# Loading of the replicated X0 rows (`rep`) for groups after the first: DRAM load plus on-chip copies

A Trainium2 kernel in raw Bass, reviewed for correctness before it was run.

## The reference

~~~python
import numpy as np
import jax
import jax.numpy as jnp
def _softmax(x, axis=-1):
    return jax.nn.softmax(x, axis=axis)
def _gelu(x):
    return jax.nn.gelu(x, approximate=True)
def _silu(x):
    return jax.nn.silu(x)
def _sigmoid(x):
    return jax.nn.sigmoid(x)
def _layernorm(x, axis=-1, eps=1e-05):
    m = jnp.mean(x, axis=axis, keepdims=True)
    v = jnp.var(x, axis=axis, keepdims=True)
    return (x - m) / jnp.sqrt(v + eps)
def _scatter_add(tgt, idx, src, axis=0):
    return tgt.at[idx].add(src)
def _segment_sum(src, seg, n):
    return jax.ops.segment_sum(src, seg, n)
kernel_name = 'mk_dlrm_tower_d1_rec_r8_05922e'
def setup_inputs(seed: int=0):
    np.random.seed(seed)
    _w = jnp.asarray
    def _rec_inputs():
        import jax
        import jax.numpy as jnp
        _tk = jax.random.key(seed)
        dense_ctx = jax.random.normal(jax.random.fold_in(_tk, 190), (512, 16), jnp.float32)
        ids = jnp.stack([jax.random.randint(jax.random.fold_in(_tk, 200 + f), (512,), 0, v, jnp.int32) for f, v in enumerate([125000, 125000, 125000, 12500, 12500, 12500, 125000, 12500, 125000, 12500, 1250, 12500, 125000, 1000, 12500, 125000, 12500, 125000, 125000, 125000, 125000, 125000, 125000, 125000, 1250, 1000, 1250, 1000, 1000, 12500, 12500, 1000, 1000, 1000, 1250, 1000, 1000, 1000, 12500])], axis=1)
        tbl_0 = 0.05 * jax.random.normal(jax.random.fold_in(_tk, 500 + 0), (125000, 16), jnp.float32)
        tbl_1 = 0.05 * jax.random.normal(jax.random.fold_in(_tk, 500 + 1), (125000, 16), jnp.float32)
        tbl_2 = 0.05 * jax.random.normal(jax.random.fold_in(_tk, 500 + 2), (125000, 16), jnp.float32)
        tbl_3 = 0.05 * jax.random.normal(jax.random.fold_in(_tk, 500 + 3), (12500, 16), jnp.float32)
        tbl_4 = 0.05 * jax.random.normal(jax.random.fold_in(_tk, 500 + 4), (12500, 16), jnp.float32)
        tbl_5 = 0.05 * jax.random.normal(jax.random.fold_in(_tk, 500 + 5), (12500, 16), jnp.float32)
        tbl_6 = 0.05 * jax.random.normal(jax.random.fold_in(_tk, 500 + 6), (125000, 16), jnp.float32)
        tbl_7 = 0.05 * jax.random.normal(jax.random.fold_in(_tk, 500 + 7), (12500, 16), jnp.float32)
        tbl_8 = 0.05 * jax.random.normal(jax.random.fold_in(_tk, 500 + 8), (125000, 16), jnp.float32)
        tbl_9 = 0.05 * jax.random.normal(jax.random.fold_in(_tk, 500 + 9), (12500, 16), jnp.float32)
        tbl_10 = 0.05 * jax.random.normal(jax.random.fold_in(_tk, 500 + 10), (1250, 16), jnp.float32)
        tbl_11 = 0.05 * jax.random.normal(jax.random.fold_in(_tk, 500 + 11), (12500, 16), jnp.float32)
        tbl_12 = 0.05 * jax.random.normal(jax.random.fold_in(_tk, 500 + 12), (125000, 16), jnp.float32)
        tbl_13 = 0.05 * jax.random.normal(jax.random.fold_in(_tk, 500 + 13), (1000, 16), jnp.float32)
        tbl_14 = 0.05 * jax.random.normal(jax.random.fold_in(_tk, 500 + 14), (12500, 16), jnp.float32)
        tbl_15 = 0.05 * jax.random.normal(jax.random.fold_in(_tk, 500 + 15), (125000, 16), jnp.float32)
        tbl_16 = 0.05 * jax.random.normal(jax.random.fold_in(_tk, 500 + 16), (12500, 16), jnp.float32)
        tbl_17 = 0.05 * jax.random.normal(jax.random.fold_in(_tk, 500 + 17), (125000, 16), jnp.float32)
        tbl_18 = 0.05 * jax.random.normal(jax.random.fold_in(_tk, 500 + 18), (125000, 16), jnp.float32)
        tbl_19 = 0.05 * jax.random.normal(jax.random.fold_in(_tk, 500 + 19), (125000, 16), jnp.float32)
        tbl_20 = 0.05 * jax.random.normal(jax.random.fold_in(_tk, 500 + 20), (125000, 16), jnp.float32)
        tbl_21 = 0.05 * jax.random.normal(jax.random.fold_in(_tk, 500 + 21), (125000, 16), jnp.float32)
        tbl_22 = 0.05 * jax.random.normal(jax.random.fold_in(_tk, 500 + 22), (125000, 16), jnp.float32)
        tbl_23 = 0.05 * jax.random.normal(jax.random.fold_in(_tk, 500 + 23), (125000, 16), jnp.float32)
        tbl_24 = 0.05 * jax.random.normal(jax.random.fold_in(_tk, 500 + 24), (1250, 16), jnp.float32)
        tbl_25 = 0.05 * jax.random.normal(jax.random.fold_in(_tk, 500 + 25), (1000, 16), jnp.float32)
        tbl_26 = 0.05 * jax.random.normal(jax.random.fold_in(_tk, 500 + 26), (1250, 16), jnp.float32)
        tbl_27 = 0.05 * jax.random.normal(jax.random.fold_in(_tk, 500 + 27), (1000, 16), jnp.float32)
        tbl_28 = 0.05 * jax.random.normal(jax.random.fold_in(_tk, 500 + 28), (1000, 16), jnp.float32)
        tbl_29 = 0.05 * jax.random.normal(jax.random.fold_in(_tk, 500 + 29), (12500, 16), jnp.float32)
        tbl_30 = 0.05 * jax.random.normal(jax.random.fold_in(_tk, 500 + 30), (12500, 16), jnp.float32)
        tbl_31 = 0.05 * jax.random.normal(jax.random.fold_in(_tk, 500 + 31), (1000, 16), jnp.float32)
        tbl_32 = 0.05 * jax.random.normal(jax.random.fold_in(_tk, 500 + 32), (1000, 16), jnp.float32)
        tbl_33 = 0.05 * jax.random.normal(jax.random.fold_in(_tk, 500 + 33), (1000, 16), jnp.float32)
        tbl_34 = 0.05 * jax.random.normal(jax.random.fold_in(_tk, 500 + 34), (1250, 16), jnp.float32)
        tbl_35 = 0.05 * jax.random.normal(jax.random.fold_in(_tk, 500 + 35), (1000, 16), jnp.float32)
        tbl_36 = 0.05 * jax.random.normal(jax.random.fold_in(_tk, 500 + 36), (1000, 16), jnp.float32)
        tbl_37 = 0.05 * jax.random.normal(jax.random.fold_in(_tk, 500 + 37), (1000, 16), jnp.float32)
        tbl_38 = 0.05 * jax.random.normal(jax.random.fold_in(_tk, 500 + 38), (12500, 16), jnp.float32)
        _rk = jax.random.fold_in(_tk, 7)
        W_top1 = 0.05 * jax.random.normal(jax.random.fold_in(_tk, 801), (400, 512), jnp.float32)
        W_top2 = 0.0441942 * jax.random.normal(jax.random.fold_in(_tk, 802), (512, 256), jnp.float32)
        W_top3 = 0.0625 * jax.random.normal(jax.random.fold_in(_tk, 803), (256, 1), jnp.float32)
        b_top1 = jnp.zeros((512,), jnp.float32)
        b_top2 = jnp.zeros((256,), jnp.float32)
        return (dense_ctx, ids, tbl_0, tbl_1, tbl_2, tbl_3, tbl_4, tbl_5, tbl_6, tbl_7, tbl_8, tbl_9, tbl_10, tbl_11, tbl_12, tbl_13, tbl_14, tbl_15, tbl_16, tbl_17, tbl_18, tbl_19, tbl_20, tbl_21, tbl_22, tbl_23, tbl_24, tbl_25, tbl_26, tbl_27, tbl_28, tbl_29, tbl_30, tbl_31, tbl_32, tbl_33, tbl_34, tbl_35, tbl_36, tbl_37, tbl_38, W_top1, b_top1, W_top2, b_top2, W_top3)
    dense_ctx, ids, tbl_0, tbl_1, tbl_2, tbl_3, tbl_4, tbl_5, tbl_6, tbl_7, tbl_8, tbl_9, tbl_10, tbl_11, tbl_12, tbl_13, tbl_14, tbl_15, tbl_16, tbl_17, tbl_18, tbl_19, tbl_20, tbl_21, tbl_22, tbl_23, tbl_24, tbl_25, tbl_26, tbl_27, tbl_28, tbl_29, tbl_30, tbl_31, tbl_32, tbl_33, tbl_34, tbl_35, tbl_36, tbl_37, tbl_38, W_top1, b_top1, W_top2, b_top2, W_top3 = _rec_inputs()
    def _L0_rec_setup():
        import jax, jax.numpy as jnp
        import numpy as np
        B, F0, D = (512, 39, 16)
        CIN = [128, 128, 128]
        def _cin_layer(X0, Xi, W, b):
            H = W.shape[0]
            F0_, Fi = (X0.shape[1], Xi.shape[1])
            Wr = W.reshape(H, F0_, Fi)
            return jnp.einsum('hjk,bjd,bkd->bhd', Wr, X0, Xi) + b[None, :, None]
        key = jax.random.key(seed)
        ks = jax.random.split(key, 4)
        x = jax.random.normal(ks[0], (B, F0, D), dtype=jnp.float32)
        fields = [F0] + CIN
        inp = {'embedded_features': x}
        for i in range(len(CIN)):
            cin = F0 * fields[i]
            cout = fields[i + 1]
            kw = jax.random.fold_in(ks[1], i)
            inp[f'W{i}'] = jax.random.normal(kw, (cout, cin), dtype=jnp.float32) / np.sqrt(cin)
            inp[f'b{i}'] = jnp.zeros((cout,), dtype=jnp.float32)
        return inp
    _L0_rec_all = _L0_rec_setup()
    _L0_rec_in = {k: v for k, v in _L0_rec_all.items() if k in ('W0', 'b0', 'W1', 'b1', 'W2', 'b2')}
    del _L0_rec_all
    return {'dense_ctx': dense_ctx, 'ids': ids, 'tbl_0': tbl_0, 'tbl_1': tbl_1, 'tbl_2': tbl_2, 'tbl_3': tbl_3, 'tbl_4': tbl_4, 'tbl_5': tbl_5, 'tbl_6': tbl_6, 'tbl_7': tbl_7, 'tbl_8': tbl_8, 'tbl_9': tbl_9, 'tbl_10': tbl_10, 'tbl_11': tbl_11, 'tbl_12': tbl_12, 'tbl_13': tbl_13, 'tbl_14': tbl_14, 'tbl_15': tbl_15, 'tbl_16': tbl_16, 'tbl_17': tbl_17, 'tbl_18': tbl_18, 'tbl_19': tbl_19, 'tbl_20': tbl_20, 'tbl_21': tbl_21, 'tbl_22': tbl_22, 'tbl_23': tbl_23, 'tbl_24': tbl_24, 'tbl_25': tbl_25, 'tbl_26': tbl_26, 'tbl_27': tbl_27, 'tbl_28': tbl_28, 'tbl_29': tbl_29, 'tbl_30': tbl_30, 'tbl_31': tbl_31, 'tbl_32': tbl_32, 'tbl_33': tbl_33, 'tbl_34': tbl_34, 'tbl_35': tbl_35, 'tbl_36': tbl_36, 'tbl_37': tbl_37, 'tbl_38': tbl_38, 'W_top1': W_top1, 'b_top1': b_top1, 'W_top2': W_top2, 'b_top2': b_top2, 'W_top3': W_top3, 'L0_rec_W0': _L0_rec_in['W0'], 'L0_rec_b0': _L0_rec_in['b0'], 'L0_rec_W1': _L0_rec_in['W1'], 'L0_rec_b1': _L0_rec_in['b1'], 'L0_rec_W2': _L0_rec_in['W2'], 'L0_rec_b2': _L0_rec_in['b2']}
def reference(dense_ctx, ids, tbl_0, tbl_1, tbl_2, tbl_3, tbl_4, tbl_5, tbl_6, tbl_7, tbl_8, tbl_9, tbl_10, tbl_11, tbl_12, tbl_13, tbl_14, tbl_15, tbl_16, tbl_17, tbl_18, tbl_19, tbl_20, tbl_21, tbl_22, tbl_23, tbl_24, tbl_25, tbl_26, tbl_27, tbl_28, tbl_29, tbl_30, tbl_31, tbl_32, tbl_33, tbl_34, tbl_35, tbl_36, tbl_37, tbl_38, W_top1, b_top1, W_top2, b_top2, W_top3, L0_rec_W0, L0_rec_b0, L0_rec_W1, L0_rec_b1, L0_rec_W2, L0_rec_b2):
    import jax
    import jax.numpy as jnp
    def _L0_rec_ref(embedded_features, W0, b0, W1, b1, W2, b2):
        import jax, jax.numpy as jnp
        import numpy as np
        B, F0, D = (512, 39, 16)
        CIN = [128, 128, 128]
        def _cin_layer(X0, Xi, W, b):
            H = W.shape[0]
            F0_, Fi = (X0.shape[1], Xi.shape[1])
            Wr = W.reshape(H, F0_, Fi)
            return jnp.einsum('hjk,bjd,bkd->bhd', Wr, X0, Xi) + b[None, :, None]
        X0 = embedded_features
        Ws = [(W0, b0), (W1, b1), (W2, b2)]
        Xi = X0
        res = []
        for W, b in Ws:
            Xi = _cin_layer(X0, Xi, W, b)
            res.append(Xi.sum(axis=2))
        return jnp.concatenate(res, axis=1)
    e = jnp.stack([tbl_0[ids[:, 0]], tbl_1[ids[:, 1]], tbl_2[ids[:, 2]], tbl_3[ids[:, 3]], tbl_4[ids[:, 4]], tbl_5[ids[:, 5]], tbl_6[ids[:, 6]], tbl_7[ids[:, 7]], tbl_8[ids[:, 8]], tbl_9[ids[:, 9]], tbl_10[ids[:, 10]], tbl_11[ids[:, 11]], tbl_12[ids[:, 12]], tbl_13[ids[:, 13]], tbl_14[ids[:, 14]], tbl_15[ids[:, 15]], tbl_16[ids[:, 16]], tbl_17[ids[:, 17]], tbl_18[ids[:, 18]], tbl_19[ids[:, 19]], tbl_20[ids[:, 20]], tbl_21[ids[:, 21]], tbl_22[ids[:, 22]], tbl_23[ids[:, 23]], tbl_24[ids[:, 24]], tbl_25[ids[:, 25]], tbl_26[ids[:, 26]], tbl_27[ids[:, 27]], tbl_28[ids[:, 28]], tbl_29[ids[:, 29]], tbl_30[ids[:, 30]], tbl_31[ids[:, 31]], tbl_32[ids[:, 32]], tbl_33[ids[:, 33]], tbl_34[ids[:, 34]], tbl_35[ids[:, 35]], tbl_36[ids[:, 36]], tbl_37[ids[:, 37]], tbl_38[ids[:, 38]]], axis=1)
    z = _L0_rec_ref(e, L0_rec_W0, L0_rec_b0, L0_rec_W1, L0_rec_b1, L0_rec_W2, L0_rec_b2)
    z = z.reshape(z.shape[0], -1)
    h = jnp.concatenate([z, dense_ctx], axis=1)
    h = jnp.maximum(h @ W_top1 + b_top1, 0.0)
    h = jnp.maximum(h @ W_top2 + b_top2, 0.0)
    y = h @ W_top3
    return y
_drawn_inputs = setup_inputs
def setup_inputs(seed=0):
    import zlib
    import numpy as np
    out = dict(_drawn_inputs(seed))
    spreads = {'b_top1': (0.0, 0.1),
     'b_top2': (0.0, 0.1),
     'L0_rec_b0': (0.0, 0.1),
     'L0_rec_b1': (0.0, 0.1),
     'L0_rec_b2': (0.0, 0.1)}
    factors = {'tbl_0': 8.0,
     'tbl_1': 6.311,
     'tbl_2': 5.347,
     'tbl_3': 7.092,
     'tbl_4': 8.0,
     'tbl_5': 8.0,
     'tbl_6': 8.0,
     'tbl_7': 6.921,
     'tbl_8': 8.0,
     'tbl_9': 8.0,
     'tbl_10': 8.0,
     'tbl_11': 6.361,
     'tbl_12': 8.0,
     'tbl_13': 8.0,
     'tbl_14': 4.308,
     'tbl_15': 5.997,
     'tbl_16': 8.0,
     'tbl_17': 8.0,
     'tbl_18': 8.0,
     'tbl_19': 6.028,
     'tbl_20': 7.17,
     'tbl_21': 8.0,
     'tbl_22': 8.0,
     'tbl_23': 8.0,
     'tbl_24': 8.0,
     'tbl_25': 7.184,
     'tbl_26': 5.78,
     'tbl_27': 8.0,
     'tbl_28': 8.0,
     'tbl_29': 8.0,
     'tbl_30': 6.985,
     'tbl_31': 6.124,
     'tbl_32': 8.0,
     'tbl_33': 6.159,
     'tbl_34': 8.0,
     'tbl_35': 7.858,
     'tbl_36': 8.0,
     'tbl_37': 6.918,
     'tbl_38': 8.0,
     'L0_rec_W0': 3.079}
    for name, (base, spread) in spreads.items():
        noise = np.random.default_rng([zlib.crc32(name.encode()), seed]).standard_normal(out[name].shape)
        drawn = base * np.exp(spread * noise) if base else spread * noise
        out[name] = jnp.asarray(drawn.astype(out[name].dtype))
    for name, factor in factors.items():
        out[name] = (out[name] * factor).astype(out[name].dtype)
    return out
~~~

## The kernel before

This version passed the check below.

~~~python
from contextlib import ExitStack
import concourse.bass as bass
from concourse import mybir
B, F, D, H = 512, 39, 16, 128
P = 128
COLS = 512
TILES_PER_GROUP = COLS // P
GROUPS = B * D // COLS
TILES = GROUPS * TILES_PER_GROUP
GB = COLS // D
TB = P // D
GROUP_ROWS = GB * F
GATHERS = -(-GROUP_ROWS // P)
ROW_PARTS = -(-GROUP_ROWS // GATHERS)
SLOT_ROWS = ROW_PARTS * GATHERS
J1 = F + 1
COPIES = P // F
PAIRS = COPIES * F
BLOCKS = -(-(F // 2 + 1) // COPIES)
REP_ROWS = PAIRS + BLOCKS - 1
UNITS = COLS // H
CHUNKS = -(-F // UNITS)
WIDTH = [min(UNITS, F - UNITS * c) for c in range(CHUNKS)]
T_BANKS = 5
ACT_CHUNKS = [0, 1, 3, 5, 7, 9]
DVE_CHUNKS = [c for c in range(CHUNKS) if c not in ACT_CHUNKS]
NA, ND = len(ACT_CHUNKS), len(DVE_CHUNKS)
SECOND_SLOTS = 3
SLOT_USES = (BLOCKS - 1) // SECOND_SLOTS
RED = 4
HR = H // RED
X0_LOADS = COPIES + 1
W2_SLOT = 3
W2_LOADS = -(-F // W2_SLOT)
W2_SLOTS = 3
SPLIT_W2_SLOTS = 6
SPLIT_G_SLOTS = 4
SMALL_LOADS = 9
WARM_UP = (5, 3, 0, 2)
WT1_LOADS = 3
PIECES = [(0, 3), (3, 4)]
FOLD = 10
TOP1, TOP2 = 512, 256
M1, M2 = TOP1 // P, TOP2 // P
FORM_AT = [6 + 4 * b for b in range(BLOCKS)]
PAIR_AT = [p + 5 for p in FORM_AT]
X0T_AT = 8
AHEAD = 2
GATHERS_AT = (4, 4, 2, 0)
G_AT = 5
G_COPY_AT = 7
BIAS_AT = 5
X1_LO_AT = 36
X1_LO_LAST_AT = 2
HALVINGS = 3
Z0_TILE = 1
SUM_AT = (1, 3, 5, 7)
def tower_program(nc, ids, starts, table, dense_t, pair_a, pair_b, w1, w2, b0, b1, b2,
                  top1, top_b1, top2, top_b2, top3, identity, sample_mask, out):
    f32, f32r, i32 = mybir.dt.float32, mybir.dt.float32r, mybir.dt.int32
    ALU = mybir.AluOpType
    ACT = mybir.ActivationFunctionType
    AX = mybir.AxisListType
    ctx = ExitStack()
    with ctx:
        def sb(name, shape, dt=f32):
            return ctx.enter_context(nc.sbuf_tensor(name, shape, dt))
        def pb(name, shape):
            return ctx.enter_context(nc.psum_tensor(name, shape, f32))
        def sem(name):
            return ctx.enter_context(nc.semaphore(name))
        ids_all = sb("ids_all", [ROW_PARTS, GROUPS * GATHERS], i32)
        table_at = sb("table_at", [ROW_PARTS, GATHERS], i32)
        idx = sb("idx", [ROW_PARTS, GATHERS], i32)
        emb = sb("emb", [ROW_PARTS, GATHERS * D])
        emb_dram = nc.dram_tensor("emb_scratch", (GROUPS * ROW_PARTS, GATHERS * D), f32, kind="Internal").ap()
        rep = sb("rep", [REP_ROWS, COLS])
        first = sb("first", [PAIRS, COLS])
        second = sb("second", [PAIRS, SECOND_SLOTS, COLS])
        x0t = sb("x0t", [P, TILES_PER_GROUP, J1])
        diag = sb("diag", [P, 2, TB, J1])
        pairs = sb("pairs", [PAIRS, 2, COLS])
        x1 = sb("x1", [P, COLS])
        x1_hi = sb("x1_hi", [P, COLS], f32r)
        x1_lo = sb("x1_lo", [P, COLS], f32r)
        prod = sb("prod", [P, 2, J1, H])
        x2 = sb("x2", [P, 2, H])
        G = sb("G", [P, J1, B])
        w1_hi = sb("w1_hi", [P, F * H], f32r)
        w1_lo = sb("w1_lo", [P, F * H], f32r)
        w2_ring = sb("w2_ring", [P, W2_SLOTS, W2_SLOT * H])
        w_pair = sb("w_pair", [PAIRS, BLOCKS * H])
        ident = sb("ident", [F, F])
        mask = sb("mask", [P, TB])
        z0 = sb("z0", [P, B])
        bias = sb("bias", [P, 2 + M1 + M2])
        bias16 = sb("bias16", [P, 1])
        wt1 = sb("wt1", [P, 4, TOP1])
        dense = sb("dense", [D, B])
        w3 = sb("w3", [P, M2])
        flat_g = G[:, :, :].rearrange("p j b -> p (j b)")
        w1_raw = flat_g[:, 0:F * H]
        at = F * H
        pair_a_raw = flat_g[0:PAIRS, at:at + BLOCKS * H]
        at += BLOCKS * H
        pair_b_raw = flat_g[0:PAIRS, at:at + BLOCKS * H]
        g_hi = w1_hi[:, 0:SPLIT_G_SLOTS * B].rearrange("p (s b) -> p s b", b=B)
        g_lo = w1_hi[:, SPLIT_G_SLOTS * B:2 * SPLIT_G_SLOTS * B].rearrange("p (s b) -> p s b", b=B)
        at = SPLIT_W2_SLOTS * W2_SLOT * H
        w2_hi = w1_lo[:, 0:at].rearrange("p (s n) -> p s n", s=SPLIT_W2_SLOTS)
        w2_lo = w1_lo[:, at:2 * at].rearrange("p (s n) -> p s n", s=SPLIT_W2_SLOTS)
        flat_p = prod[:, :, :, :].rearrange("p a j h -> p (a j h)")
        wt2 = flat_p[:, 0:M1 * TOP2].rearrange("p (c n) -> p c n", c=M1)
        at = M1 * TOP2
        h1 = flat_p[:, at:at + M1 * B].rearrange("p (c n) -> p c n", c=M1)
        at += M1 * B
        h2 = flat_p[:, at:at + M2 * B].rearrange("p (c n) -> p c n", c=M2)
        at += M2 * B
        z2 = flat_p[:, at:at + B]
        y = flat_p[0:1, at + B:at + 2 * B]
        t_bank = [pb(f"t_bank{i}", [P, COLS]) for i in range(T_BANKS)]
        x0t_bank = pb("x0t_bank", [P, COLS])
        x1_bank = pb("x1_bank", [P, COLS])
        small_bank = pb("small_bank", [P, COLS])
        h1_bank = [x1_bank, x0t_bank, t_bank[2], t_bank[3]]
        h2_bank = [t_bank[1], t_bank[4]]
        g_psum = small_bank[:, 0:TB * J1].rearrange("p (b j) -> p b j", b=TB)
        x0t_psum = x0t_bank[:, 0:TILES_PER_GROUP * F].rearrange("p (s f) -> p s f", f=F)
        ids_loaded = sem("ids_loaded")
        w_loaded = sem("w_loaded")
        small_loaded = sem("small_loaded")
        ones_set = sem("ones_set")
        bias16_ready = sem("bias16_ready")
        index_ready = sem("index_ready")
        gathered = sem("gathered")
        emb_stored = sem("emb_stored")
        w_split_hi = sem("w_split_hi")
        w_split_lo = sem("w_split_lo")
        w_pair_ready = sem("w_pair_ready")
        x0_loaded = sem("x0_loaded")
        first_ready = sem("first_ready")
        second_ready = [sem(f"second_ready{i}") for i in range(SECOND_SLOTS)]
        x0t_mm = sem("x0t_mm")
        x0t_ready = sem("x0t_ready")
        pair_ready = sem("pair_ready")
        pair_mm = sem("pair_mm")
        x1_ready = sem("x1_ready")
        x1_hi_ready = sem("x1_hi_ready")
        x1_lo_ready = sem("x1_lo_ready")
        halved = sem("halved")
        z0_ready = sem("z0_ready")
        t_mm = sem("t_mm")
        act_scaled = sem("act_scaled")
        dve_scaled = sem("dve_scaled")
        summed = sem("summed")
        folded = sem("folded")
        diag_ready = sem("diag_ready")
        g_mm = sem("g_mm")
        g_copied = sem("g_copied")
        w2_loaded = [sem(f"w2_loaded{i}") for i in range(W2_SLOTS)]
        w2_hi_ready = sem("w2_hi_ready")
        w2_lo_ready = sem("w2_lo_ready")
        g_hi_ready = sem("g_hi_ready")
        g_lo_ready = sem("g_lo_ready")
        z2_mm = sem("z2_mm")
        z2_ready = sem("z2_ready")
        wt1_loaded = sem("wt1_loaded")
        wt2_loaded = sem("wt2_loaded")
        top_mm = sem("top_mm")
        h_ready = sem("h_ready")
        y_ready = sem("y_ready")
        y_stored = sem("y_stored")
        block = ctx.enter_context(nc.Block())
        def scaled_before(t, c):
            tile, chunk = (t, c - T_BANKS) if c >= T_BANKS else (t - 1, c - T_BANKS + CHUNKS)
            if chunk in ACT_CHUNKS:
                return act_scaled, tile * NA + (ACT_CHUNKS.index(chunk) + 1)
            return dve_scaled, tile * ND + (DVE_CHUNKS.index(chunk) + 1)
        @block.sync
        def _(sp):
            sp.dma_start(ids_all[:, :], ids).then_inc(ids_loaded, 16)
            sp.dma_start(table_at[:, :], starts).then_inc(ids_loaded, 16)
            sp.dma_start(pair_a_raw, pair_a).then_inc(w_loaded, 16)
            sp.dma_start(pair_b_raw, pair_b).then_inc(w_loaded, 16)
            sp.dma_start(w1_raw, w1).then_inc(w_loaded, 16)
            for slot in range(2):
                sp.dma_start(prod[:, slot, F, :], b1.to_broadcast([P, H])).then_inc(small_loaded, 16)
            sp.dma_start(mask[:, :], sample_mask).then_inc(small_loaded, 16)
            sp.dma_start(ident[:, :], identity).then_inc(small_loaded, 16)
            sp.dma_start(bias[:, 0:1], b0).then_inc(small_loaded, 16)
            sp.dma_start(bias[:, 1:2], b2).then_inc(small_loaded, 16)
            sp.dma_start(bias[:, 2:2 + M1], top_b1).then_inc(small_loaded, 16)
            sp.dma_start(bias[:, 2 + M1:], top_b2).then_inc(small_loaded, 16)
            sp.dma_start(w3[:, :], top3).then_inc(small_loaded, 16)
            emb_rows = emb_dram.rearrange("p (i d) -> (p i) d", d=D)
            def store_rows(g):
                sp.wait_ge(gathered, (g + 1) * (16 * GATHERS))
                sp.dma_start(emb_dram[bass.ds(g * ROW_PARTS, ROW_PARTS), :], emb[:, :]).then_inc(emb_stored, 16)
            def load_x0(g):
                sp.wait_ge(emb_stored, (g + 1) * 16)
                src = emb_rows[bass.ds(g * SLOT_ROWS, GROUP_ROWS), :].rearrange("(b f) d -> f b d", f=F)
                for row in range(0, REP_ROWS, F):
                    n = min(F, REP_ROWS - row)
                    sp.dma_start(rep[row:row + n, :].rearrange("f (b d) -> f b d", d=D), src[0:n]).then_inc(x0_loaded, 16)
            def factors(g):
                sp.wait_ge(x0_loaded, (g + 1) * (16 * X0_LOADS))
                for i in range(COPIES):
                    row = -i * BLOCKS % F
                    sp.dma_start(first[i * F:(i + 1) * F, :], rep[row:row + F, :]).then_inc(first_ready, 16)
                for b in range(1, BLOCKS):
                    if b > SECOND_SLOTS:
                        sp.wait_ge(pair_ready, g * BLOCKS + (b + 1 - SECOND_SLOTS))
                    k = (b - 1) % SECOND_SLOTS
                    sp.dma_start(second[:, k, :], rep[b:b + PAIRS, :]).then_inc(second_ready[k], 16)
            store_rows(0)
            load_x0(0)
            factors(0)
            for i in range(W2_SLOTS):
                sp.dma_start(w2_ring[:, i, :], w2[:, i * W2_SLOT * H:(i + 1) * W2_SLOT * H]).then_inc(w2_loaded[i], 16)
            sp.dma_start(wt1[:, 0:3, :], top1[0:3 * P, :].rearrange("(c p) n -> p c n", p=P)).then_inc(wt1_loaded, 16)
            sp.dma_start(wt1[0:D, 3, :], top1[3 * P:, :]).then_inc(wt1_loaded, 16)
            sp.dma_start(dense[:, :], dense_t).then_inc(wt1_loaded, 16)
            with sp.Fori(1, GROUPS) as g:
                sp.wait_ge(pair_ready, g * BLOCKS)
                sp.wait_ge(x0t_mm, g)
                store_rows(g)
                load_x0(g)
                factors(g)
            for i in range(W2_SLOTS, W2_LOADS):
                n = min(W2_SLOT, F - i * W2_SLOT)
                sp.wait_ge(w2_lo_ready, i - W2_SLOTS + 1)
                sp.dma_start(w2_ring[:, i % W2_SLOTS, 0:n * H],
                             w2[:, i * W2_SLOT * H:(i * W2_SLOT + n) * H]).then_inc(w2_loaded[i % W2_SLOTS], 16)
            sp.wait_ge(summed, TILES * RED)
            sp.dma_start(wt2, top2.rearrange("(c p) n -> p c n", p=P)).then_inc(wt2_loaded, 16)
            sp.wait_ge(y_ready, 1)
            sp.dma_start(out.rearrange("b o -> o b"), y).then_inc(y_stored, 16)
            sp.wait_ge(y_stored, 16)
        @block.gpsimd
        def _(pool):
            pool.memset(x0t[:, :, :], 1.0).then_inc(ones_set, 1)
            pool.wait_ge(ids_loaded, 16 * 2)
            def index(g, first=False):
                if not first:
                    pool.wait_ge(gathered, g * (16 * GATHERS))
                pool.tensor_tensor(idx[:, :], ids_all[:, bass.ds(g * GATHERS, GATHERS)], table_at[:, :],
                                   ALU.add).then_inc(index_ready, 1)
                pool.wait_ge(index_ready, g + 1)
                if not first:
                    pool.wait_ge(emb_stored, g * 16)
            def gather(i):
                pool.indirect_dma_start(
                    out=emb[:, i * D:(i + 1) * D], out_offset=None, in_=table,
                    in_offset=bass.IndirectOffsetOnAxis(ap=idx[:, i:i + 1], axis=0),
                ).then_inc(gathered, 16)
            def diagonal(t, slot, first):
                pool.wait_ge(x0t_ready, t + 1)
                if not first:
                    pool.wait_ge(g_mm, t - 1)
                pool.tensor_tensor(
                    diag[:, slot % 2, :, :],
                    x0t[:, slot:slot + 1, :].to_broadcast([P, TB, J1]),
                    mask[:, :].unsqueeze(2).to_broadcast([P, TB, J1]), ALU.mult).then_inc(diag_ready, 1)
            def fold(t, slot):
                ends = 2 * FOLD // UNITS
                pool.wait_ge(act_scaled, t * NA + sum(c < ends for c in ACT_CHUNKS))
                pool.wait_ge(dve_scaled, t * ND + sum(c < ends for c in DVE_CHUNKS))
                pool.tensor_tensor(prod[:, slot % 2, FOLD:2 * FOLD, :], prod[:, slot % 2, FOLD:2 * FOLD, :],
                                   prod[:, slot % 2, 0:FOLD, :], ALU.add).then_inc(folded, 1)
            def sum_z0(g):
                pool.wait_ge(x1_lo_ready, (g + 1) * len(PIECES))
                by_d = x1[:, :].rearrange("p (b d) -> p b d", d=D)
                n, halvings = D // 2, 0
                while n > 1:
                    pool.tensor_tensor(by_d[:, :, 0:n], by_d[:, :, 0:n], by_d[:, :, n:2 * n], ALU.add).then_inc(halved, 1)
                    n, halvings = n // 2, halvings + 1
                    pool.wait_ge(halved, g * HALVINGS + halvings)
                pool.tensor_tensor(z0[:, bass.ds(g * GB, GB)].unsqueeze(2), by_d[:, :, 0:1], by_d[:, :, 1:2],
                                   ALU.add).then_inc(z0_ready, 1)
            for g in range(AHEAD):
                index(g, first=g == 0)
                for i in range(GATHERS):
                    gather(i)
            pool.wait_ge(small_loaded, 16 * SMALL_LOADS)
            def group(g, first=False, gathers=True):
                for s in range(TILES_PER_GROUP):
                    t = g * TILES_PER_GROUP + s
                    if gathers and s == 0:
                        index(g + AHEAD)
                    fold(t, s)
                    diagonal(t, s, first and s < 2)
                    if s == Z0_TILE:
                        sum_z0(g)
                    if gathers:
                        for i in range(sum(GATHERS_AT[:s]), sum(GATHERS_AT[:s + 1])):
                            gather(i)
            group(0, first=True)
            with pool.Fori(1, GROUPS - AHEAD) as g:
                group(g)
            with pool.Fori(GROUPS - AHEAD, GROUPS) as g:
                group(g, gathers=False)
            pool.wait_ge(t_mm, TILES * CHUNKS)
            for i in range(W2_LOADS):
                slot, n = i % SPLIT_W2_SLOTS, min(W2_SLOT, F - i * W2_SLOT) * H
                raw = w2_ring[:, i % W2_SLOTS, 0:n]
                pool.wait_ge(w2_loaded[i % W2_SLOTS], 16 * (i // W2_SLOTS + 1))
                if i >= SPLIT_W2_SLOTS:
                    pool.wait_ge(z2_mm, (i - SPLIT_W2_SLOTS + 1) * W2_SLOT)
                if i >= W2_SLOTS:
                    pool.tensor_copy(w2_hi[:, slot, 0:n], raw).then_inc(w2_hi_ready, 1)
                pool.wait_ge(w2_hi_ready, i + 1)
                pool.tensor_tensor(w2_lo[:, slot, 0:n], raw, w2_hi[:, slot, 0:n],
                                   ALU.subtract).then_inc(w2_lo_ready, 1)
        @block.tensor
        def _(pe):
            def pair_product(g, b):
                pe.wait_ge(pair_ready, g * BLOCKS + (b + 1))
                if b == 0 and not (isinstance(g, int) and g == 0):
                    pe.wait_ge(x1_ready, g)
                pe.matmul(x1_bank[:, :], w_pair[:, b * H:(b + 1) * H], pairs[:, b % 2, :],
                          start=b == 0, stop=b == BLOCKS - 1).then_inc(pair_mm, 1)
            def transpose_x0(g, first):
                if first:
                    pe.wait_ge(x0_loaded, 16 * X0_LOADS)
                for s in range(TILES_PER_GROUP):
                    mm = pe.transpose(x0t_psum[:, s, :], rep[0:F, s * P:(s + 1) * P], ident[:, :])
                mm.then_inc(x0t_mm, 1)
            def g_product(t, slot):
                pe.wait_ge(summed, (t + 1) * RED)
                pe.wait_ge(diag_ready, t + 1)
                if not (isinstance(t, int) and t == 0):
                    pe.wait_ge(g_copied, t)
                pe.matmul(small_bank[:, 0:TB * J1], x2[:, slot % 2, :],
                          diag[:, slot % 2, :, :].rearrange("p b j -> p (b j)"),
                          start=True, stop=True).then_inc(g_mm, 1)
            def t_chunk(t, s, c, first_tile, then_x0t):
                if then_x0t is not None:
                    pe.wait_ge(x0_loaded, (then_x0t + 1) * (16 * X0_LOADS))
                    pe.wait_ge(x0t_ready, then_x0t * TILES_PER_GROUP)
                if not (first_tile and c < T_BANKS):
                    pe.wait_ge(*scaled_before(t, c))
                cols = slice(c * COLS, c * COLS + WIDTH[c] * H)
                acc = t_bank[c % T_BANKS][:, 0:WIDTH[c] * H]
                hi, lo = x1_hi[:, s * P:(s + 1) * P], x1_lo[:, s * P:(s + 1) * P]
                pe.matmul(acc, hi, w1_hi[:, cols], start=True, stop=False)
                pe.matmul(acc, hi, w1_lo[:, cols], start=False, stop=False)
                pe.matmul(acc, lo, w1_hi[:, cols], start=False, stop=True).then_inc(t_mm, 1)
            def group(g, first=False, last=False):
                for s in range(TILES_PER_GROUP):
                    t = g * TILES_PER_GROUP + s
                    pe.wait_ge(x1_lo_ready, g * len(PIECES) + (1 if s < 3 else 2))
                    for c in range(CHUNKS):
                        p = s * CHUNKS + c
                        t_chunk(t, s, c, first and s == 0, g + 1 if p == X0T_AT and not last else None)
                        if c == G_AT and not (first and s < 2):
                            g_product(t - 2, s)
                        if not last:
                            if p == X0T_AT:
                                transpose_x0(g + 1, False)
                            if p in PAIR_AT:
                                pair_product(g + 1, PAIR_AT.index(p))
            def warm_up(n):
                for _ in range(n):
                    pe.matmul(t_bank[T_BANKS - 1][:, :], w_pair[:, 0:P], w_pair[:, 0:COLS], start=True, stop=True)
            pe.wait_ge(w_pair_ready, 1)
            warm_up(WARM_UP[0])
            pe.wait_ge(small_loaded, 16 * SMALL_LOADS)
            transpose_x0(0, True)
            warm_up(WARM_UP[1])
            for b in range(BLOCKS):
                pair_product(0, b)
                warm_up(WARM_UP[2])
            warm_up(WARM_UP[3])
            pe.wait_ge(w_split_lo, 1)
            group(0, first=True)
            with pe.Fori(1, GROUPS - 1) as g:
                group(g)
            group(GROUPS - 1, last=True)
            g_product(TILES - 2, 0)
            def first_layer(m, rows, weights, features, start=False, stop=False):
                return pe.matmul(h1_bank[m][:, :], wt1[0:rows, weights, m * P:(m + 1) * P], features,
                                 start=start, stop=stop)
            pe.wait_ge(wt1_loaded, 16 * WT1_LOADS)
            pe.wait_ge(z0_ready, GROUPS)
            for m in range(M1):
                if m == 2:
                    pe.wait_ge(act_scaled, TILES * NA)
                    pe.wait_ge(dve_scaled, TILES * ND)
                if m == M1 - 1:
                    g_product(TILES - 1, 1)
                first_layer(m, P, 0, z0[:, :], start=True)
                first_layer(m, D, 3, dense[:, :])
            for j in range(F):
                i, k = j // W2_SLOT % SPLIT_W2_SLOTS, j % W2_SLOT
                if k == 0:
                    pe.wait_ge(w2_lo_ready, j // W2_SLOT + 1)
                pe.wait_ge(g_hi_ready, j + 1)
                hi, lo = w2_hi[:, i, k * H:(k + 1) * H], w2_lo[:, i, k * H:(k + 1) * H]
                acc, slot = t_bank[0][:, :], j % SPLIT_G_SLOTS
                pe.matmul(acc, hi, g_hi[:, slot, :], start=j == 0, stop=False)
                pe.matmul(acc, lo, g_hi[:, slot, :], start=False, stop=False)
                pe.wait_ge(g_lo_ready, j + 1)
                pe.matmul(acc, hi, g_lo[:, slot, :], start=False, stop=j == F - 1).then_inc(z2_mm, 1)
            for m in range(M1):
                first_layer(m, P, 1, G[:, F, :])
            pe.wait_ge(z2_ready, 1)
            for m in range(M1):
                first_layer(m, P, 2, z2, stop=True).then_inc(top_mm, 1)
            pe.wait_ge(wt2_loaded, 16)
            for m in range(M2):
                for c in range(M1):
                    pe.wait_ge(h_ready, c + 1)
                    mm = pe.matmul(h2_bank[m][:, :], wt2[:, c, m * P:(m + 1) * P], h1[:, c, :],
                                   start=c == 0, stop=c == M1 - 1)
                mm.then_inc(top_mm, 1)
            for m in range(M2):
                pe.wait_ge(h_ready, M1 + m + 1)
                mm = pe.matmul(small_bank[0:1, :], w3[:, m:m + 1], h2[:, m, :], start=m == 0, stop=m == M2 - 1)
            mm.then_inc(top_mm, 1)
        @block.scalar
        def _(act):
            def copy_x0t(g, s, first):
                t = g * TILES_PER_GROUP + s
                act.wait_ge(x0t_mm, g + 1)
                if not first:
                    prev = t - TILES_PER_GROUP
                    act.wait_ge(act_scaled, (prev + 1) * NA)
                    act.wait_ge(dve_scaled, (prev + 1) * ND)
                    act.wait_ge(diag_ready, prev + 1)
                act.activation(x0t[:, s, 0:F], x0t_psum[:, s, :], ACT.Copy).then_inc(x0t_ready, 1)
            def bias_x1(g, first):
                act.wait_ge(pair_mm, (g + 1) * BLOCKS)
                if not first:
                    act.wait_ge(x1_lo_ready, g * len(PIECES))
                    act.wait_ge(z0_ready, g)
                act.activation(x1[:, :], x1_bank[:, :], ACT.Identity, bias=bias[:, 0:1]).then_inc(x1_ready, 1)
            def split_x1_hi(g, i, first):
                a, b = PIECES[i]
                act.wait_ge(x1_ready, g + 1)
                if not first:
                    act.wait_ge(t_mm, (g - 1) * (TILES_PER_GROUP * CHUNKS) + b * CHUNKS)
                act.activation(x1_hi[:, a * P:b * P], x1[:, a * P:b * P], ACT.Copy).then_inc(x1_hi_ready, 1)
            def copy_g(t, g, s):
                act.wait_ge(g_mm, t + 1)
                act.activation(G[:, :, bass.ds(g * GB + s * TB, TB)].rearrange("p j b -> p b j"),
                               g_psum, ACT.Copy).then_inc(g_copied, 1)
            def scale_chunk(t, s, c, first):
                act.wait_ge(t_mm, t * CHUNKS + (c + 1))
                if c == ACT_CHUNKS[0]:
                    act.wait_ge(x0t_ready, t + 1)
                    if not (first and s < 2):
                        act.wait_ge(summed, (t - 1) * RED)
                for u in range(WIDTH[c]):
                    j = c * UNITS + u
                    last = act.activation(prod[:, s % 2, j, :], t_bank[c % T_BANKS][:, u * H:(u + 1) * H],
                                          ACT.Copy, scale=x0t[:, s, j:j + 1])
                last.then_inc(act_scaled, 1)
            def group(g, first=False, last=False):
                for s in range(TILES_PER_GROUP):
                    t = g * TILES_PER_GROUP + s
                    for c in ACT_CHUNKS:
                        scale_chunk(t, s, c, first)
                        if s == 0 and c == ACT_CHUNKS[1]:
                            split_x1_hi(g, 1, first)
                        if c == 0:
                            if s > 0 and not last:
                                copy_x0t(g + 1, s - 1, False)
                            if s == 0 and not first:
                                copy_x0t(g, TILES_PER_GROUP - 1, False)
                        if c == G_COPY_AT and not (first and s < 2):
                            copy_g(t - 2, g if s >= 2 else g - 1, (s - 2) % TILES_PER_GROUP)
                        if not last:
                            if s == 3 and c == BIAS_AT:
                                bias_x1(g + 1, False)
                                split_x1_hi(g + 1, 0, False)
            act.wait_ge(w_loaded, 16 * 3)
            act.activation(w1_hi[:, :], w1_raw, ACT.Copy).then_inc(w_split_hi, 1)
            act.wait_ge(ones_set, 1)
            act.wait_ge(small_loaded, 16 * SMALL_LOADS)
            for s in range(TILES_PER_GROUP):
                copy_x0t(0, s, True)
            bias_x1(0, True)
            split_x1_hi(0, 0, True)
            group(0, first=True)
            with act.Fori(1, GROUPS - 1) as g:
                group(g)
            group(GROUPS - 1, last=True)
            copy_g(TILES - 2, GROUPS - 1, 2)
            act.wait_ge(t_mm, TILES * CHUNKS)
            for i in range(W2_SLOTS):
                act.wait_ge(w2_loaded[i], 16)
                act.activation(w2_hi[:, i, :], w2_ring[:, i, :], ACT.Copy).then_inc(w2_hi_ready, 1)
            copy_g(TILES - 1, GROUPS - 1, 3)
            act.wait_ge(g_copied, TILES)
            for j in range(F):
                if j >= SPLIT_G_SLOTS:
                    act.wait_ge(z2_mm, j - SPLIT_G_SLOTS + 1)
                act.activation(g_hi[:, j % SPLIT_G_SLOTS, :], G[:, j, :], ACT.Copy).then_inc(g_hi_ready, 1)
            act.wait_ge(bias16_ready, 1)
            act.wait_ge(z2_mm, F)
            act.activation(z2, t_bank[0][:, :], ACT.Identity, bias=bias16[:, 0:1]).then_inc(z2_ready, 1)
            for m in range(M1):
                act.wait_ge(top_mm, m + 1)
                act.activation(h1[:, m, :], h1_bank[m][:, :], ACT.Relu, bias=bias[:, 2 + m:3 + m]).then_inc(h_ready, 1)
            for m in range(M2):
                act.wait_ge(top_mm, M1 + m + 1)
                act.activation(h2[:, m, :], h2_bank[m][:, :], ACT.Relu,
                               bias=bias[:, 2 + M1 + m:3 + M1 + m]).then_inc(h_ready, 1)
            act.wait_ge(top_mm, M1 + M2 + 1)
            act.activation(y, small_bank[0:1, :], ACT.Copy).then_inc(y_ready, 1)
        @block.vector
        def _(dve):
            def form_pairs(g, b, at_start):
                if b == 0:
                    dve.wait_ge(first_ready, (g + 1) * (16 * COPIES))
                else:
                    k = (b - 1) % SECOND_SLOTS
                    dve.wait_ge(second_ready[k], g * (16 * SLOT_USES) + 16 * ((b - 1) // SECOND_SLOTS + 1))
                if not (at_start and b < 2):
                    dve.wait_ge(pair_mm, g * BLOCKS + max(b - 1, 0))
                dve.tensor_tensor(pairs[:, b % 2, :], first[:, :], rep[0:PAIRS, :] if b == 0 else second[:, k, :],
                                  ALU.mult).then_inc(pair_ready, 1)
            def split_x1_lo(g, i):
                a, b = PIECES[i]
                dve.wait_ge(x1_hi_ready, g * len(PIECES) + (i + 1))
                dve.tensor_tensor(x1_lo[:, a * P:b * P], x1[:, a * P:b * P], x1_hi[:, a * P:b * P],
                                  ALU.subtract).then_inc(x1_lo_ready, 1)
            def scale_chunk(t, s, c, first):
                dve.wait_ge(t_mm, t * CHUNKS + (c + 1))
                if c == DVE_CHUNKS[0]:
                    dve.wait_ge(x0t_ready, t + 1)
                    if not (first and s < 2):
                        dve.wait_ge(summed, (t - 1) * RED)
                j, n = c * UNITS, WIDTH[c]
                dve.tensor_tensor(prod[:, s % 2, j:j + n, :],
                                  t_bank[c % T_BANKS][:, 0:n * H].rearrange("p (j h) -> p j h", h=H),
                                  x0t[:, s, j:j + n].unsqueeze(2).to_broadcast([P, n, H]),
                                  ALU.mult).then_inc(dve_scaled, 1)
            def sum_over_j(t, slot, i, first):
                if i == 0:
                    dve.wait_ge(act_scaled, (t + 1) * NA)
                    dve.wait_ge(dve_scaled, (t + 1) * ND)
                    dve.wait_ge(folded, t + 1)
                    if not first:
                        dve.wait_ge(g_mm, t - 1)
                h = slice(i * HR, (i + 1) * HR)
                dve.tensor_reduce(x2[:, slot % 2, h], prod[:, slot % 2, FOLD:, h].rearrange("p j h -> p h j"),
                                  AX.X, ALU.add).then_inc(summed, 1)
            def group(g, first=False, last=False):
                for s in range(TILES_PER_GROUP):
                    t = g * TILES_PER_GROUP + s
                    for c in range(CHUNKS):
                        p = s * CHUNKS + c
                        if c in DVE_CHUNKS:
                            scale_chunk(t, s, c, first)
                        if not last:
                            if p in FORM_AT:
                                form_pairs(g + 1, FORM_AT.index(p), False)
                            if p == X1_LO_AT:
                                split_x1_lo(g + 1, 0)
                        if p == X1_LO_LAST_AT:
                            split_x1_lo(g, 1)
                        if c in SUM_AT and not (first and s == 0):
                            sum_over_j(t - 1, s + 1, SUM_AT.index(c), first and s < 3)
            dve.wait_ge(w_loaded, 16 * 3)
            dve.tensor_tensor(w_pair[:, :], pair_a_raw, pair_b_raw, ALU.add).then_inc(w_pair_ready, 1)
            dve.wait_ge(w_split_hi, 1)
            dve.tensor_tensor(w1_lo[:, :], w1_raw, w1_hi[:, :], ALU.subtract).then_inc(w_split_lo, 1)
            dve.wait_ge(small_loaded, 16 * SMALL_LOADS)
            dve.tensor_scalar(bias16[:, :], bias[:, 1:2], float(D), None, ALU.mult).then_inc(bias16_ready, 1)
            for b in range(BLOCKS):
                form_pairs(0, b, True)
            split_x1_lo(0, 0)
            group(0, first=True)
            with dve.Fori(1, GROUPS - 1) as g:
                group(g)
            group(GROUPS - 1, last=True)
            for i in range(RED):
                sum_over_j(TILES - 1, 1, i, False)
            for j in range(F):
                dve.wait_ge(g_hi_ready, j + 1)
                dve.tensor_tensor(g_lo[:, j % SPLIT_G_SLOTS, :], G[:, j, :], g_hi[:, j % SPLIT_G_SLOTS, :],
                                  ALU.subtract).then_inc(g_lo_ready, 1)
def kernel(**inputs):
    import numpy as np
    import concourse.bacc as _bacc
    from concourse.bass_utils import run_bass_kernel_spmd as _run
    w0 = np.asarray(inputs["L0_rec_W0"]).reshape(H, F, F)
    def in_blocks(w, keep):
        wide = np.concatenate([w, w], axis=0)
        wide = np.ascontiguousarray(np.concatenate([wide, wide], axis=1))
        out = np.zeros((BLOCKS, COPIES, F, H), w.dtype)
        for b in range(BLOCKS):
            for i in range(COPIES):
                if keep(b + i * BLOCKS):
                    out[b, i] = wide[-i * BLOCKS % F:, b:].diagonal()[:, 0:F].T
        return out.reshape(BLOCKS, PAIRS, H).transpose(1, 0, 2).reshape(PAIRS, BLOCKS * H)
    def by_k(w):
        return np.ascontiguousarray(np.asarray(w).reshape(H, F, H).transpose(2, 1, 0)).reshape(H, F * H)
    sample_mask = np.repeat(np.eye(TB, dtype=np.float32), D, axis=0)
    tables = [np.asarray(inputs[f"tbl_{f}"]) for f in range(F)]
    start = np.cumsum([0] + [t.shape[0] for t in tables[:-1]])
    starts = np.zeros(SLOT_ROWS, np.int32)
    starts[:GROUP_ROWS] = np.tile(start, GB)
    ids = np.asarray(inputs["ids"]).reshape(GROUPS, GROUP_ROWS)
    padding = np.zeros((GROUPS, SLOT_ROWS - GROUP_ROWS), ids.dtype)
    ids = np.concatenate([ids, padding], axis=1).reshape(GROUPS, ROW_PARTS, GATHERS).transpose(1, 0, 2)
    arrays = {
        "ids": np.ascontiguousarray(ids).reshape(ROW_PARTS, GROUPS * GATHERS),
        "starts": starts.reshape(ROW_PARTS, GATHERS),
        "table": np.concatenate(tables),
        "dense_t": np.ascontiguousarray(np.asarray(inputs["dense_ctx"]).T),
        "pair_a": in_blocks(w0.transpose(1, 2, 0), lambda shift: 2 * shift < F),
        "pair_b": in_blocks(w0.transpose(2, 1, 0), lambda shift: 0 < 2 * shift < F),
        "w1": by_k(inputs["L0_rec_W1"]),
        "w2": by_k(inputs["L0_rec_W2"]),
        "b0": np.asarray(inputs["L0_rec_b0"]).reshape(H, 1),
        "b1": np.asarray(inputs["L0_rec_b1"]).reshape(1, H),
        "b2": np.asarray(inputs["L0_rec_b2"]).reshape(H, 1),
        "top1": np.ascontiguousarray(inputs["W_top1"]),
        "top_b1": np.ascontiguousarray(np.asarray(inputs["b_top1"]).reshape(M1, P).T),
        "top2": np.ascontiguousarray(inputs["W_top2"]),
        "top_b2": np.ascontiguousarray(np.asarray(inputs["b_top2"]).reshape(M2, P).T),
        "top3": np.ascontiguousarray(np.asarray(inputs["W_top3"]).reshape(M2, P).T),
        "identity": np.eye(F, dtype=np.float32),
        "sample_mask": sample_mask,
    }
    nc = _bacc.Bacc("TRN2", target_bir_lowering=False, num_devices=1)
    aps = {n: nc.dram_tensor(f"in_{n}", a.shape, mybir.dt.from_np(a.dtype), kind="ExternalInput").ap()
           for n, a in arrays.items()}
    out = nc.dram_tensor("out_y", (B, 1), mybir.dt.float32, kind="ExternalOutput").ap()
    tower_program(nc, out=out, **aps)
    r = _run(nc, [{f"in_{n}": a for n, a in arrays.items()}], core_ids=[0])
    return r.results[0]["out_y"]
~~~

## The change

The tile `rep` holds the 39 embedding rows of a group three times over, plus six more rows. Until now all four pieces were read from the DRAM scratch in 64-byte runs. From group 1 on, only the first 39 rows come from DRAM. Once they have landed, the other pieces are copied from them inside SBUF with full 2 KiB rows, which takes far fewer descriptors. Group 0 keeps the four parallel DRAM loads, since nothing can hide its latency.

~~~diff
--- before.py
+++ after.py
@@ -195,14 +195,19 @@
             emb_rows = emb_dram.rearrange("p (i d) -> (p i) d", d=D)
             def store_rows(g):
                 sp.wait_ge(gathered, (g + 1) * (16 * GATHERS))
                 sp.dma_start(emb_dram[bass.ds(g * ROW_PARTS, ROW_PARTS), :], emb[:, :]).then_inc(emb_stored, 16)
-            def load_x0(g):
+            def load_x0(g, at_once):
                 sp.wait_ge(emb_stored, (g + 1) * 16)
                 src = emb_rows[bass.ds(g * SLOT_ROWS, GROUP_ROWS), :].rearrange("(b f) d -> f b d", f=F)
                 for row in range(0, REP_ROWS, F):
                     n = min(F, REP_ROWS - row)
-                    sp.dma_start(rep[row:row + n, :].rearrange("f (b d) -> f b d", d=D), src[0:n]).then_inc(x0_loaded, 16)
+                    if row == 0 or at_once:
+                        sp.dma_start(rep[row:row + n, :].rearrange("f (b d) -> f b d", d=D), src[0:n]).then_inc(x0_loaded, 16)
+                    else:
+                        if row == F:
+                            sp.wait_ge(x0_loaded, g * (16 * X0_LOADS) + 16)
+                        sp.dma_start(rep[row:row + n, :], rep[0:n, :]).then_inc(x0_loaded, 16)
             def factors(g):
                 sp.wait_ge(x0_loaded, (g + 1) * (16 * X0_LOADS))
                 for i in range(COPIES):
                     row = -i * BLOCKS % F
@@ -212,9 +217,9 @@
                         sp.wait_ge(pair_ready, g * BLOCKS + (b + 1 - SECOND_SLOTS))
                     k = (b - 1) % SECOND_SLOTS
                     sp.dma_start(second[:, k, :], rep[b:b + PAIRS, :]).then_inc(second_ready[k], 16)
             store_rows(0)
-            load_x0(0)
+            load_x0(0, at_once=True)
             factors(0)
             for i in range(W2_SLOTS):
                 sp.dma_start(w2_ring[:, i, :], w2[:, i * W2_SLOT * H:(i + 1) * W2_SLOT * H]).then_inc(w2_loaded[i], 16)
             sp.dma_start(wt1[:, 0:3, :], top1[0:3 * P, :].rearrange("(c p) n -> p c n", p=P)).then_inc(wt1_loaded, 16)
@@ -223,9 +228,9 @@
             with sp.Fori(1, GROUPS) as g:
                 sp.wait_ge(pair_ready, g * BLOCKS)
                 sp.wait_ge(x0t_mm, g)
                 store_rows(g)
-                load_x0(g)
+                load_x0(g, at_once=False)
                 factors(g)
             for i in range(W2_SLOTS, W2_LOADS):
                 n = min(W2_SLOT, F - i * W2_SLOT)
                 sp.wait_ge(w2_lo_ready, i - W2_SLOTS + 1)
~~~

## The check

The check is the build for the chip, then a run in the instruction-level simulator with its race detector on. The run must end, and the outputs must be finite and agree with the reference within bounds. The ways it can end:

A. it passes
B. a data race: two accesses to the same memory (SBUF, PSUM or DRAM) that nothing orders, a PSUM bank conflict among them
C. a semaphore race: a wait that different increments can meet, or an increment or clear that is not ordered with a wait and can change what the wait sees
D. deadlock or hang: instructions wait on each other for ever, whether the build finds the cycle, the simulator stops, or the run times out
E. NaN or inf turns up in an output or on the way
F. wrong values: finite, but they differ from the reference by more than the check allows
G. a read of memory that was never written or still holds another tile's data, or an access out of bounds
H. the build refuses the kernel: no space, an operand or instruction that the hardware rules do not allow, or a check of the builder such as low-precision accumulation
I. the chip stops the program with an error

## The review, before the run

**Geometry.** F = 39 gives COPIES = 3, PAIRS = 117, BLOCKS = 7 and REP_ROWS = 123. `range(0, REP_ROWS, F)` yields rows 0, 39, 78, 117 with n = 39, 39, 39, 6. That is four DMAs, so X0_LOADS = 4 still holds on both branches. Each group adds exactly 64 to `x0_loaded`.

**New read after write on `rep[0:39]`.** This place deserves the least trust. The copies read rows that a DMA from the same queue has just written, and queue order does not order data. The Trainium skill's page on DMA says a dependent DMA must wait for the full completion increment of the earlier one. The code does this with `sp.wait_ge(x0_loaded, g * (16 * X0_LOADS) + 16)`, placed at `row == F`, before the first copy. The later two copies follow on the same sequencer, so they are covered too.

**Can other increments meet that wait?** For g = 1 the threshold is 80. `factors(0)` on the same engine has waited for 64, so all of group 0 has landed, and of the DMAs that raise `x0_loaded` only the row-0 DMA is in flight. Its 16 increments are the only way from 64 to 80. For g = 15 the threshold is 976, from a settled 960. The copies are issued only after the wait, so their increments cannot stand in for the first load.

**The full-count waits.** `factors(g)` and PE's `pe.wait_ge(x0_loaded, (then_x0t + 1) * (16 * X0_LOADS))` need all four DMAs: 128 for g = 1, 1024 for g = 15. Group g+1's first increment cannot satisfy PE's wait for group g. SP holds `load_x0(g + 1)` behind `sp.wait_ge(x0t_mm, ...)`, which the transposes of group g raise after that wait.

**Overwriting `rep`.**
- `sp.wait_ge(pair_ready, g * BLOCKS)` covers DVE's read of `rep[0:PAIRS]` at b = 0.
- It also covers the `first` and `second` DMA reads, because `form_pairs` waits on `first_ready` and `second_ready` before it signals.
- `x0t_mm` covers PE's transposes of `rep[0:F]`.
- The new readers of `rep[0:39]` are the copies. Their completion is part of the 64 that `factors(g)` awaits before the next trip's row-0 load.

**Overlap among the copies.** Sources are `rep[0:39]`, `rep[0:39]` and `rep[0:6]`. Destinations are rows 39–77, 78–116 and 117–122. All are disjoint from the sources and from each other, and shared reads are harmless. The old code already had four concurrent DMAs writing these row ranges.

**Values.** Every copied row starts at a multiple of 39, so row `row + f` must hold field f, which is `rep[f]`. The old code wrote `src[0:n]` into the same rows. The result is bit-identical, with no cast.

**Layout and rules.** Both sides are [n, 512] fp32 with partitions in dim 0 and a contiguous row. SBUF-to-SBUF DMAs from `rep` on SP already exist for `first` and `second`. Nothing in PSUM is touched.

**Uninitialised reads.** Row 0's DMA fills 39 × (32 × 16) = 39 × 512 elements, so the copies read only written bytes. All 123 rows are written each group.

**`emb` and the scratch.** `emb_stored` still gates both the scratch read and the reuse of `emb` by the gathers. `store_rows` is unchanged.

**Deadlock.** The added wait depends only on a DMA already issued, itself gated by `emb_stored`. No engine must make progress for it to be met, so it adds no cycle. Other engines wait on totals that are still reached.

**Build.** The threshold is an affine expression in the loop register, like `g * BLOCKS + (b + 1 - SECOND_SLOTS)`. Group 0 uses a Python integer and takes the `at_once` branch, so it emits no new wait.

The remaining doubt is a builder or detector objection to one DMA reading and writing the same tensor, although the rows are disjoint.

A 94%, B 2%, C 1%, D 1%, E 0.3%, F 0.5%, G 0.4%, H 0.6%, I 0.2%

Forecast: A.

## The result

The version passed the check.

## Which parts matter

Each of these was run through the same check:

- the change without its part at lines 204 to 204 (from `sp.dma_start(rep[row:row + n, :].rearrange("f (b d) -> f b d", d=D), s`) of the kernel before: passed the check

## Why

The change adds one new read after write, rows 39–122 of `rep` copied from rows 0–38, and orders it with one new wait. The run with the race detector on accepted it.

**The copies after the first load.** `sp.dma_start(rep[row:row + n, :], rep[0:n, :])` reads rows that the row-0 DMA writes. Both are issued from `sp`, which does not order their data. What orders them is `sp.wait_ge(x0_loaded, g * (16 * X0_LOADS) + 16)`, placed before the first copy.

The numbers are exact. At g = 1 the semaphore rests at 64, because `factors(0)` has waited for 64 on the same engine. Of the DMAs that raise `x0_loaded`, only the row-0 load is then in flight, so 80 can be reached only when all of its 16 increments have arrived. At g = 15 the same step goes from 960 to 976. The copies are issued after the wait, so they cannot help to meet it.

**Nearby slips (none was run).**
- Without `+ 16` the threshold would be met already, and the copies would race with the load.
- With `+ 32` `sp` would wait for increments of a copy that it had not yet issued, and would hang.
- Had a copy or another `x0_loaded` DMA been issued before the wait, different increments could have met 80.

**The full totals.** Rows 0, 39, 78 and 117 still give four DMAs per group, so X0_LOADS = 4 stays right. `factors(g)` and PE's wait before `transpose_x0` still need 64 more per group. Three copies share the semaphore in flight, but nothing waits for a value between the first load and the full total.

**Reuse of `rep` on the next trip.** The copies are new readers of rows 0–38. `factors(g)` opens with `sp.wait_ge(x0_loaded, (g + 1) * (16 * X0_LOADS))`, so they have finished before `sp` reaches the next `load_x0`. The older readers are covered as before. `sp.wait_ge(pair_ready, g * BLOCKS)` covers DVE and the DMAs into `first` and `second`, and `sp.wait_ge(x0t_mm, g)` covers the transposes.

**Values.** Each piece starts at a multiple of F, so row `row + f` needs field f, which is `rep[f]`. Sources lie in rows 0–38 and destinations in rows 39–122, so no copy reads what another copy writes.

**What the evidence settles.** The run without the part at line 204 keeps the old DRAM load for every piece and also passed. It shows that the added parameter and the changed calls are harmless by themselves. It says nothing about the wait, since the dependence is absent there. No run kept the copies and dropped the wait, so its necessity rests on reading the code. Whether group 0 could also use the copies is not run. By the counts it would wait for 16 with only the row-0 load in flight on `x0_loaded`. No timing is shown, so the gain from fewer descriptors is not settled either.

## On a chip

The Trainium skill's page "DMA: Bandwidth & Descriptors" says that only a DMA's full 16 means its data has landed. By its rule for the engine count, an HWDGE transfer whose slowest dimension is 39 on both sides would use 13 engines, with the other 3 increments posted at once; the `+ 16` wait asks for the full count. No chip run is shown, so this ordering on hardware, and any speed gain, rest on that page and on the code.

## The review in hindsight

The forecast of A was right. The deciding step was the one on the new wait: "Its 16 increments are the only way from 64 to 80." It combined the settled value left by `factors(0)` with the fact that the copies are issued after the wait, and so closed both the data race and the semaphore race at the riskiest place. The check that the copies finish before the next row-0 load, through the total of 64 in `factors(g)`, closed the reuse hazard.

The last doubt, a builder or detector objection to a DMA from `rep` to `rep`, is answered by the pass. No real flaw shows in the argument.

## What to carry to other kernels

When an independent load is replaced by a copy of an earlier load's result, a new read after write appears, and the Trainium skill's page on DMA says that the same queue does not order it. Check that a wait for the full increment stands before the first copy, and that nothing else in flight on that semaphore could meet it. Then count the increments per trip against every existing total, and check that the new readers finish before the source is written again.
